# A change to a kernel

A Trainium2 kernel in Tile for eight cores. Each change is traced through the code before it is run; then its result is given, and at the end why.

## The inputs

From the reference program:

~~~python
kernel_name = 'mk_conv_attn_hybrid_d2_conv_nchw512_r2_1d8b85'
~~~

The reference program's inputs, by name, type and shape, before any split over the cores:

~~~text
x: bfloat16 [8, 256, 32, 32]
L0_conv_gn_w: bfloat16 [256]
L0_conv_gn_b: bfloat16 [256]
L0_conv_w_qkv: bfloat16 [768, 256]
L0_conv_b_qkv: bfloat16 [768]
L0_conv_w_proj: bfloat16 [256, 256]
L0_conv_b_proj: bfloat16 [256]
L1_attn_Wqk: bfloat16 [256, 512]
L1_attn_bqk: bfloat16 [512]
L1_attn_lepe_w: bfloat16 [256, 1, 3]
L1_attn_lepe_b: bfloat16 [256]
L1_ffn_fc1_w: bfloat16 [1024, 256]
L1_ffn_fc1_b: bfloat16 [1024]
L1_ffn_fc2_w: bfloat16 [128, 1024]
L1_ffn_fc2_b: bfloat16 [128]
~~~

## The kernel

This version passes the check below. Lines that stand in the diff are not repeated here, as marked.

~~~python
import math
import numpy as np
import ml_dtypes
from concourse import mybir
from concourse.libnrt import (
    TRN2_NUM_CORES_PER_NODE,
    PhysicalAddress,
    get_dma_mask_from_physical,
    logical_to_physical_core_id,
)
BF = mybir.dt.bfloat16
F32 = mybir.dt.float32
# ... lines 13 to 19 stand in the diff
    p = np.arange(128)
    parts = {}
    parts["ident"] = np.eye(128)
    parts["gn"] = (p[:, None] // 8 == p[None, :] // 8) / 8.0
    c = np.eye(256) - 1.0 / 256
    parts["cen"] = np.concatenate([c[:128], c[128:]], axis=1)
    n, m = 128, 256
    pos = np.linspace(0.0, 1.0, m, dtype=np.float32) * np.float32(n - 1)
    i0 = np.clip(np.floor(pos).astype(np.int32), 0, n - 2)
    w = pos - i0
    g = np.zeros((m, m))
    ch = np.arange(m)
    for cp in range(m):
        g[cp, ch // 2 == i0[cp]] += 0.5 * (1 - w[cp])
        g[cp, ch // 2 == i0[cp] + 1] += 0.5 * w[cp]
    parts["g"] = np.concatenate([g[:128], g[128:]], axis=1)
    parts["e"] = 0.5 * (ch[None, :] // 2 == p[:, None])
    parts["pair"] = -0.25 * (p[:, None] // 2 == p[None, :] // 2)
    parts["mask"] = 1.0 * (p[:, None] // 32 == p[None, :] // 32)
    rot = np.zeros((128, 128))
    for d in range(128):
        if d % 32 < 16:
            rot[d, d + 16] = -1.0
        else:
            rot[d, d - 16] = 1.0
    parts["rot"] = rot
    parts["rott"] = rot.T
    inv = 1.0 / 10000.0 ** (np.arange(0, 32, 2) / 32.0)
    t = np.arange(1024)
    ang = t[:, None] * inv[None, :]
    parts["cosc"] = np.cos(ang).T[p % 16]
    parts["sinc"] = np.sin(ang).T[p % 16]
    parts["cost"] = np.cos(ang).reshape(8, 128, 16).transpose(1, 0, 2).reshape(128, 128)
    parts["sint"] = np.sin(ang).reshape(8, 128, 16).transpose(1, 0, 2).reshape(128, 128)
    off = 0
    cols = {}
    for k, v in parts.items():
        cols[k] = (off, v.shape[1])
        off += v.shape[1]
    arr = np.concatenate([v.astype(np.float32) for v in parts.values()], axis=1)
    return np.ascontiguousarray(arr.astype(ml_dtypes.bfloat16)), cols
def kernel(tc, ins, outs):
    nc = tc.nc
    out = outs[0]
    arr, cols = _consts()
    cdram = nc.inline_tensor(arr, name="hyb_consts")
    scale = 1.0 / math.sqrt(32.0)
    with (
        tc.sbuf_pool(name="const", bufs=1) as cp,
        tc.sbuf_pool(name="big", bufs=1) as bp,
        tc.sbuf_pool(name="work", bufs=2) as wp,
        tc.psum_pool(name="ps", bufs=1) as pp,
    ):
        def ps(nm, tag="s"):
            return pp.tile([128, 1024], F32, name=nm, tag=tag, bufs=3 if tag == "s" else 1)
        res = bp.tile([128, 2, 2, 512], BF, name="res")
# ... lines 76 to 97 stand in the diff
        bv = cp.tile([128, 256], BF, name="bv")
        nc.vector.memset(bv[:], 0.0)
        nc.gpsimd.dma_start(
# ... lines 101 to 191 stand in the diff
                for h in range(2):
# ... lines 193 to 289 stand in the diff
            for m in range(2):
                mm(pv[:, 0:512], lhsT=onem[:], rhs=sq[:, m * 512:(m + 1) * 512], start=(m == 0), stop=(m == 1))
            rs = wp.tile([128, 512], F32, name="rs")
            nc.scalar.activation(out=rs[:], in_=pv[:, 0:512], func=ACT.Ln, bias=epsc[:, 0:1])
# ... lines 294 to 326 stand in the diff
                tok = 1 + n * 512 + t * 128
                o = pk[:, t * 256:(t + 1) * 256]
                for k in range(2):
                    mm(o, lhsT=y1[:, k, tok:tok + 128], rhs=wqk[:, k, 256:512], start=(k == 0), stop=False)
# ... lines 331 to 345 stand in the diff
        mask = C("mask")
        pkv = ps("pkv", "a")
        for m in range(2):
            ms = slice(m * 128, (m + 1) * 128)
            for i, (l, rr) in enumerate(((kt, None), (kc, vv), (ks, vv))):
                o = pkv[:, m * 512 + i * 128:m * 512 + (i + 1) * 128]
                for t in range(8):
                    mm(o, lhsT=l[:, t, ms], rhs=onek[:] if rr is None else rr[:, t, ms], start=(t == 0), stop=(t == 7))
            nc.vector.tensor_mul(out=bd[:, m, :], in0=pkv[:, m * 512:m * 512 + 128], in1=mask)
            for i in range(2):
                nc.vector.scalar_tensor_tensor(out=ab[:, m, i, :], in0=pkv[:, m * 512 + (1 + i) * 128:m * 512 + (2 + i) * 128], scalar=1.0 / 1024, in1=mask, op0=ALU.mult, op1=ALU.mult)
        pm = ps("pm")
        for m in range(2):
            o = pm[:, m * 512:m * 512 + 128]
            mm(o, lhsT=ident, rhs=ab[:, m, 0, :], start=True, stop=False)
            mm(o, lhsT=C("rott"), rhs=ab[:, m, 1, :], start=False, stop=True)
            o = pm[:, m * 512 + 128:m * 512 + 256]
# ... lines 363 to 368 stand in the diff
        for n in range(2):
# ... lines 370 to 414 stand in the diff
                mm(o, lhsT=C("pair"), rhs=sp[:, m, ns], start=True, stop=False)
                for b in range(8):
                    mm(o, lhsT=w2e[:, b, m * 128:(m + 1) * 128], rhs=hg[:, b, :], start=False, stop=(b == 7))
                nc.vector.scalar_tensor_tensor(
                    out=res[:, n, m, :].rearrange("p (i two) -> p i two", two=2),
                    in0=o.unsqueeze(2).to_broadcast([128, 256, 2]),
                    scalar=fb[:, m:m + 1],
                    in1=w2[:, m, H[n]].rearrange("p (i two) -> p i two", two=2),
                    op0=ALU.add, op1=ALU.add,
                )
        ov = out.rearrange("r (m p) h w -> p r m (h w)", p=128)
        with tc.collective(replica_groups=[list(range(8))], shared_outs=[obuf[:]], sems=2) as cc:
            for arm in tc.SwitchCoreId([mybir.EngineType.Pool, mybir.EngineType.SP], n=TRN2_NUM_CORES_PER_NODE):
                me = arm.logical % 8
                node = arm.node_id_4
                root = logical_to_physical_core_id(arm.logical - me, node)
                pa = PhysicalAddress.from_phys(root, node_id=node)
                mask_ = get_dma_mask_from_physical(arm.pa.phys, root)
                if not me:
                    cc.wait_entry_barrier(synchronizes=[obuf[:]])
                for n in range(2):
                    if me:
                        cc.remote_dma(
                            obuf[:, n, me].rearrange("p m c -> p (m c)"),
                            res[:, n].rearrange("p m c -> p (m c)"),
                            remote_sem=cc.sems[n], pid=pa.pnc, routing_id=pa.rid, dma_engine_mask=mask_,
                        )
                    else:
                        nc.sync.dma_start(out=ov[:, 0, :, H[n]], in_=res[:, n])
                        inc = 0
                        for r in range(1, 8):
                            sp_ = logical_to_physical_core_id(arm.logical + r, node)
                            inc += bin(get_dma_mask_from_physical(sp_, root)).count("1")
                        cc.wait_inc(cc.sems[n], inc, acquire=[obuf[:, n]])
                        for r in range(1, 8):
                            nc.sync.dma_start(out=ov[:, r, :, H[n]], in_=obuf[:, n, r])
~~~

## The check

Each version is built for the chip and then run in the instruction-level simulator with its race detector on. The run must end, and the outputs must be finite and agree with the reference within bounds. A version can fail by a data race, a semaphore race, a deadlock, NaN or inf, wrong values, a read of memory that it has not written, or a refusal by the build. The simulator fills memory that was never written with NaN and refuses most reads of bytes that still belong to an earlier tile. Tile gives a tile its slot at its first write; tiles of one tag take their slots in the order in which the code first writes them, while other ready work may be reordered; a deadlock over slots is found when the kernel is built. The race detector takes semaphore waits and drains, with what follows from them, as order. Queue order serves between TensorE's matmuls and transposes, except in the row-tile case below; on another engine it does not order a compute instruction's write after an earlier compute instruction's read, whatever the distance. It also counts as data races, when nothing orders them, two engines on one PSUM bank and 32-partition quadrant, reads included; two matmuls from different row tiles of one tiling mode into one bank and quadrant; and two Pool instructions in which different Q7 cores both read or both write the same 16 partitions, the cores being counted from each operand's start partition. A wait on an engine's compute instruction covers its earlier compute instructions. Most reads of SBUF or PSUM bytes last written under another tensor's name are refused, padding included.

## Change 1, to the kernel above

~~~diff
--- before.py
+++ after.py
@@ -13,7 +13,7 @@
 ACT = mybir.ActivationFunctionType
 ALU = mybir.AluOpType
 AX = mybir.AxisListType
-_CONST_COLS = {}
+NWARM = 12
 def input_shard_spec():
     return {"x": (("core_a", "core_b", "hbm"), None, None, None)}
 def _consts():
@@ -76,22 +76,20 @@
         obuf = bp.tile([128, 2, 8, 2, 512], BF, name="obuf")
         xs = bp.tile([128, 2, 1024], BF, name="xs", tag="sh_xs")
         xin = ins["x"][0].rearrange("(m p) h w -> p m (h w)", p=128)
-        nc.sync.dma_start(out=xs[:, 0, :], in_=xin[:, 0, :])
-        nc.scalar.dma_start(out=xs[:, 1, :], in_=xin[:, 1, :])
         cst = cp.tile([128, arr.shape[1]], BF, name="cst")
-        early = cols["cen"][0]
-        nc.gpsimd.dma_start(out=cst[:, :early], in_=cdram[:, :early])
         wq = bp.tile([128, 6, 256], BF, name="wq")
-        nc.sync.dma_start(out=wq[:], in_=ins["L0_conv_w_qkv"].rearrange("(b p) c -> p b c", p=128))
-        def C(name, a=0, b=None):
-            o, n = cols[name]
-            return cst[:, o + a:o + (n if b is None else b)]
         st = cp.tile([16, 128], BF, name="st")
         two = lambda k: ins[k].rearrange("(a b) -> a b", b=128)
         bqkv = ins["L0_conv_b_qkv"].rearrange("(g h w) -> g h w", g=2, w=96)
         st3 = st[:].rearrange("r (h w) -> r h w", w=32)
+        early = cols["cen"][0]
+        nc.sync.dma_start(out=xs[:, 0, :], in_=xin[:, 0, :])
+        nc.scalar.dma_start(out=xs[:, 1, :], in_=xin[:, 1, :])
+        nc.sync.dma_start(out=cst[:, :early], in_=cdram[:, :early])
         nc.scalar.dma_start(out=st[0:2, :], in_=two("L0_conv_gn_w"))
+        nc.sync.dma_start(out=wq[:], in_=ins["L0_conv_w_qkv"].rearrange("(b p) c -> p b c", p=128))
         nc.scalar.dma_start(out=st[2:4, :], in_=two("L0_conv_gn_b"))
+        nc.scalar.preload_act_table_set("natural_log_exp_and_others")
         for g in range(2):
             nc.gpsimd.dma_start(out=st3[4 + g:5 + g], in_=bqkv[g:g + 1, :, 0:32])
             nc.gpsimd.dma_start(out=st3[6 + g:7 + g], in_=bqkv[g:g + 1, :, 32:64])
@@ -101,91 +99,86 @@
             out=bv[0:1, :].rearrange("p (h w) -> p h w", w=32),
             in_=ins["L0_conv_b_qkv"].rearrange("(o h w) -> o h w", o=1, w=96)[:, :, 64:96],
         )
-        nc.scalar.dma_start(out=st[8:10, :], in_=two("L0_conv_b_proj"))
-        nc.scalar.dma_start(out=st[10:12, :], in_=two("L1_attn_lepe_b"))
-        nc.scalar.dma_start(out=st[12:13, :], in_=two("L1_ffn_fc2_b"))
-        lw = cp.tile([2, 384], BF, name="lw")
-        nc.scalar.dma_start(out=lw[:], in_=ins["L1_attn_lepe_w"].rearrange("(a b) o k -> a (b o k)", a=2))
-        wpj = bp.tile([128, 2, 256], BF, name="wpj")
-        nc.sync.dma_start(out=wpj[:], in_=ins["L0_conv_w_proj"].rearrange("(b p) c -> p b c", p=128))
-        nc.sync.dma_start(out=cst[:, early:], in_=cdram[:, early:])
-        wqk = bp.tile([128, 2, 512], BF, name="wqk")
-        nc.sync.dma_start(out=wqk[:], in_=ins["L1_attn_Wqk"].rearrange("(b p) c -> p b c", p=128))
-        f1 = bp.tile([128, 8, 256], BF, name="f1", tag="sh_f1")
-        nc.sync.dma_start(out=f1[:], in_=ins["L1_ffn_fc1_w"].rearrange("(b p) c -> p b c", p=128))
-        f2 = bp.tile([128, 1024], BF, name="f2")
-        nc.sync.dma_start(out=f2[:], in_=ins["L1_ffn_fc2_w"][:, :])
-        bk = cp.tile([128, 512], BF, name="bk")
-        nc.vector.memset(bk[:], 0.0)
-        nc.scalar.dma_start(out=bk[0:1, :], in_=ins["L1_attn_bqk"].rearrange("(o c) -> o c", o=1))
-        f1b = cp.tile([128, 1024], BF, name="f1b")
-        nc.vector.memset(f1b[:], 0.0)
-        nc.scalar.dma_start(out=f1b[0:1, :], in_=ins["L1_ffn_fc1_b"].rearrange("(o c) -> o c", o=1))
-        nc.scalar.preload_act_table_set("natural_log_exp_and_others")
+        nc.sync.dma_start(out=st[8:10, :], in_=two("L0_conv_b_proj"))
+        nc.sync.dma_start(out=st[10:12, :], in_=two("L1_attn_lepe_b"))
+        nc.sync.dma_start(out=st[12:13, :], in_=two("L1_ffn_fc2_b"))
         ones = cp.tile([128, 512], BF, name="ones")
         nc.vector.memset(ones[:], 1.0)
         onem = cp.tile([128, 128], BF, name="onem")
         nc.vector.memset(onem[:], 1.0 / 256)
         onek = cp.tile([128, 128], BF, name="onek")
         nc.vector.memset(onek[:], 1.0 / 1024)
+        epsc = cp.tile([128, 3], F32, name="epsc")
+        nc.vector.memset(epsc[:, 0:2], 1e-5)
+        nc.vector.memset(epsc[:, 2:3], 1e-6)
+        bk = cp.tile([128, 512], BF, name="bk")
+        nc.vector.memset(bk[:], 0.0)
+        def C(name, a=0, b=None):
+            o, n = cols[name]
+            return cst[:, o + a:o + (n if b is None else b)]
         ident = C("ident")
         mm = nc.tensor.matmul
-        colp = ps("colp")
-        mm(colp[:, 0:13], lhsT=st[0:13, :], rhs=ident[0:13, 0:13], start=True, stop=True)
-        lw3 = lw[:].rearrange("a (b k) -> a b k", k=3)
-        for j in range(3):
-            mm(colp[:, 13 + 2 * j:15 + 2 * j], lhsT=lw3[:, :, j], rhs=ident[0:2, 0:2], start=True, stop=True)
-        col = cp.tile([128, 24], F32, name="col")
-        nc.vector.tensor_copy(out=col[:, 0:19], in_=colp[:, 0:19])
-        wT = bp.tile([128, 2, 3, 256], BF, name="wT")
-        for k in range(2):
-            wtp = ps("wtp")
-            for b in range(6):
-                mm(wtp[:, b * 128:(b + 1) * 128], lhsT=wq[:, b, k * 128:(k + 1) * 128], rhs=ident, start=True, stop=True)
-            src = wtp[:, 0:768].rearrange("p (h j w) -> p h j w", j=3, w=32)
-            for j in range(3):
-                dst = wT[:, k, j, :].rearrange("p (h w) -> p h w", w=32)
-                if j == 2:
-                    nc.scalar.copy(out=dst, in_=src[:, :, j, :])
-                else:
-                    nc.vector.tensor_copy(out=dst, in_=src[:, :, j, :])
+        warm = ps("warm")
+        for i in range(NWARM):
+            mm(warm[:, 0:512], lhsT=ones[:, 0:128], rhs=ones[:], start=True, stop=True)
         s6 = wp.tile([128, 2, 2, 6], F32, name="s6", bufs=1)
         mv = wp.tile([128, 2, 2], F32, name="mv", bufs=1)
-        s4 = wp.tile([128, 2, 2], F32, name="s4", bufs=1)
         gnf = cp.tile([128, 128], F32, name="gnf")
         nc.gpsimd.tensor_copy(out=gnf[:], in_=C("gn"))
         for m in range(2):
             for h in range(2):
                 nc.vector.bn_stats(out=s6[:, m, h, :], in_=xs[:, m, h * 512:(h + 1) * 512])
             nc.vector.bn_aggr(out=mv[:, m, :], in_=s6[:, m, :, :].rearrange("p a b -> p (a b)"))
-        nc.vector.tensor_copy(out=s4[:, 0, :], in_=mv[:, :, 0])
-        nc.vector.tensor_mul(out=s4[:, 1, :], in0=mv[:, :, 0], in1=mv[:, :, 0])
-        nc.vector.tensor_add(out=s4[:, 1, :], in0=s4[:, 1, :], in1=mv[:, :, 1])
+            nc.vector.scalar_tensor_tensor(out=mv[:, m, 1:2], in0=mv[:, m, 0:1], scalar=mv[:, m, 0:1], in1=mv[:, m, 1:2], op0=ALU.mult, op1=ALU.add)
         gp = ps("gp")
-        mm(gp[:, 0:4], lhsT=gnf[:], rhs=s4[:].rearrange("p a b -> p (a b)"), start=True, stop=True)
-        gs = wp.tile([128, 4], F32, name="gs", bufs=1)
-        nc.vector.tensor_copy(out=gs[:], in_=gp[:, 0:4])
+        mm(gp[:, 0:4], lhsT=gnf[:], rhs=mv[:].rearrange("p a b -> p (a b)"), start=True, stop=True)
+        gs = wp.tile([128, 2, 2], F32, name="gs", bufs=1)
+        nc.vector.tensor_copy(out=gs[:].rearrange("p a b -> p (a b)"), in_=gp[:, 0:4])
         gv = wp.tile([128, 2], F32, name="gv", bufs=1)
-        nc.vector.tensor_mul(out=gv[:], in0=gs[:, 0:2], in1=gs[:, 0:2])
-        nc.vector.tensor_sub(out=gv[:], in0=gs[:, 2:4], in1=gv[:])
-        epsc = cp.tile([128, 3], F32, name="epsc")
-        nc.vector.memset(epsc[:, 0:2], 1e-5)
-        nc.vector.memset(epsc[:, 2:3], 1e-6)
+        nc.vector.tensor_mul(out=gv[:], in0=gs[:, :, 0], in1=gs[:, :, 0])
+        nc.vector.tensor_sub(out=gv[:], in0=gs[:, :, 1], in1=gv[:])
         nc.scalar.activation(out=gv[:], in_=gv[:], func=ACT.Ln, bias=epsc[:, 0:1])
         nc.scalar.activation(out=gv[:], in_=gv[:], func=ACT.Exp, scale=-0.5)
+        col = cp.tile([128, 24], F32, name="col")
+        colp = ps("colp")
+        mm(colp[:, 0:13], lhsT=st[0:13, :], rhs=ident[0:13, 0:13], start=True, stop=True)
+        nc.vector.tensor_copy(out=col[:, 0:13], in_=colp[:, 0:13])
+        wT = bp.tile([128, 2, 3, 256], BF, name="wT")
+        for k in range(2):
+            wtp = ps("wtp")
+            for b in range(6):
+                mm(wtp[:, b * 128:(b + 1) * 128], lhsT=wq[:, b, k * 128:(k + 1) * 128], rhs=ident, start=True, stop=True)
+            src = wtp[:, 0:768].rearrange("p (h j w) -> p j h w", j=3, w=32)
+            nc.scalar.copy(out=wT[:, k].rearrange("p j (h w) -> p j h w", w=32), in_=src)
         gA = wp.tile([128, 2], F32, name="gA", bufs=1)
         gB = wp.tile([128, 2], F32, name="gB", bufs=1)
         nc.vector.tensor_mul(out=gA[:], in0=gv[:], in1=col[:, 0:2])
-        nc.vector.tensor_mul(out=gB[:], in0=gs[:, 0:2], in1=gA[:])
+        nc.vector.tensor_mul(out=gB[:], in0=gs[:, :, 0], in1=gA[:])
         nc.vector.tensor_sub(out=gB[:], in0=col[:, 2:4], in1=gB[:])
         xn = bp.tile([128, 2, 1024], BF, name="xn", tag="sh_xn")
         for m in range(2):
             nc.vector.tensor_scalar(out=xn[:, m, :], in0=xs[:, m, :], scalar1=gA[:, m:m + 1], scalar2=gB[:, m:m + 1], op0=ALU.mult, op1=ALU.add)
+        wpj = bp.tile([128, 2, 256], BF, name="wpj")
+        wqk = bp.tile([128, 2, 512], BF, name="wqk")
+        f1 = bp.tile([128, 8, 256], BF, name="f1", tag="sh_f1")
+        f2 = bp.tile([128, 1024], BF, name="f2")
+        lw = cp.tile([2, 384], BF, name="lw")
+        st2 = cp.tile([8, 128], BF, name="st2")
+        nc.sync.dma_start(out=cst[:, early:], in_=cdram[:, early:])
+        nc.sync.dma_start(out=wpj[:], in_=ins["L0_conv_w_proj"].rearrange("(b p) c -> p b c", p=128))
+        nc.sync.dma_start(out=f1[:], in_=ins["L1_ffn_fc1_w"].rearrange("(b p) c -> p b c", p=128))
+        nc.sync.dma_start(out=f2[:], in_=ins["L1_ffn_fc2_w"][:, :])
+        nc.sync.dma_start(out=lw[:], in_=ins["L1_attn_lepe_w"].rearrange("(a b) o k -> a (b o k)", a=2))
+        nc.sync.dma_start(out=st2[:], in_=two("L1_ffn_fc1_b"))
+        nc.sync.dma_start(out=bk[0:1, :], in_=ins["L1_attn_bqk"].rearrange("(o c) -> o c", o=1))
+        nc.sync.dma_start(out=wqk[:], in_=ins["L1_attn_Wqk"].rearrange("(b p) c -> p b c", p=128))
         xb = bp.tile([128, 2, 1024], BF, name="xb")
-        for m in range(2):
-            nc.gpsimd.tensor_scalar(out=xb[:, m, :], in0=xs[:, m, :], scalar1=col[:, 8 + m:9 + m], scalar2=1.0, op0=ALU.add, op1=ALU.mult)
-        qk = bp.tile([128, 2, 2, 1024], BF, name="qk")
-        vt = bp.tile([128, 8, 256], BF, name="vt")
+        xbl = bp.tile([128, 2, 1024], BF, name="xbl")
+        qk = bp.tile([128, 2, 2, 1024], BF, name="qk", tag="sh_qk")
+        kf = bp.tile([128, 2, 1024], BF, name="kf", tag="sh_kf")
+        vt = bp.tile([128, 8, 256], BF, name="vt", tag="sh_vt")
+        fac = cp.tile([128, 2], F32, name="fac")
+        flag = cp.tile([128, 2], F32, name="flag")
         def proj_qk(g):
             for j in range(2):
                 p = ps("pqk")
@@ -193,97 +186,189 @@
                     for k in range(2):
                         mm(p[:, h * 512:(h + 1) * 512], lhsT=wT[:, k, j, g * 128:(g + 1) * 128], rhs=xn[:, k, h * 512:(h + 1) * 512], start=(k == 0), stop=(k == 1))
                 bias = col[:, 4 + 2 * j + g:5 + 2 * j + g]
-                if j == 0:
-                    nc.vector.tensor_scalar(out=qk[:, j, g, :], in0=p[:], scalar1=bias, scalar2=scale, op0=ALU.add, op1=ALU.mult)
+                if j == 0 or g == 1:
+                    nc.vector.tensor_scalar(out=qk[:, j, g, :], in0=p[:], scalar1=bias, scalar2=scale if j == 0 else 1.0, op0=ALU.add, op1=ALU.mult)
                 else:
                     nc.scalar.activation(out=qk[:, j, g, :], in_=p[:], func=ACT.Identity, bias=bias)
+        def proj_v():
+            for tt in range(2):
+                p = ps("pv", "a")
+                for t in range(4):
+                    sl = p[:, t * 256:(t + 1) * 256]
+                    tok = (tt * 4 + t) * 128
+                    for k in range(2):
+                        mm(sl, lhsT=xn[:, k, tok:tok + 128], rhs=wT[:, k, 2, :], start=(k == 0), stop=False)
+                    mm(sl, lhsT=ones[:, 0:128], rhs=bv[:], start=False, stop=True)
+                nc.vector.tensor_copy(out=vt[:, tt * 4:tt * 4 + 4, :], in_=p[:].rearrange("p (t c) -> p t c", c=256))
+        def bound(g):
+            nq = wp.tile([128, 2], F32, name="nq")
+            for j in range(2):
+                q2 = wp.tile([128, 1024], BF, name="q2")
+                nc.gpsimd.tensor_mul(out=q2[:], in0=qk[:, j, g, :], in1=qk[:, j, g, :])
+                p = ps("pn")
+                for h in range(2):
+                    mm(p[:, h * 512:(h + 1) * 512], lhsT=C("mask"), rhs=q2[:, h * 512:(h + 1) * 512], start=True, stop=True)
+                nc.vector.tensor_reduce(out=nq[:, j:j + 1], in_=p[:], axis=AX.X, op=ALU.max)
+            b2 = wp.tile([128, 2], F32, name="b2")
+            nc.vector.tensor_scalar(out=b2[:, 0:1], in0=nq[:, 0:1], scalar1=nq[:, 1:2], scalar2=4096.0 / 6084.0, op0=ALU.mult, op1=ALU.mult)
+            nc.vector.tensor_scalar(out=flag[:, g:g + 1], in0=b2[:, 0:1], scalar1=4096.0, scalar2=1.0, op0=ALU.is_gt, op1=ALU.mult)
+            nc.vector.tensor_scalar(out=b2[:, 0:1], in0=b2[:, 0:1], scalar1=4096.0, scalar2=1.0, op0=ALU.max, op1=ALU.mult)
+            nc.vector.reciprocal(out=b2[:, 1:2], in_=b2[:, 0:1])
+            nc.vector.tensor_scalar(out=fac[:, g:g + 1], in0=b2[:, 1:2], scalar1=4096.0, scalar2=1.0, op0=ALU.mult, op1=ALU.mult)
+            nc.vector.tensor_scalar(out=kf[:, g, :], in0=qk[:, 1, g, :], scalar1=fac[:, g:g + 1], scalar2=1.0, op0=ALU.mult, op1=ALU.mult)
         proj_qk(0)
-        for tt in range(2):
-            p = ps("pv", "a" if tt == 0 else "s")
-            for t in range(4):
-                sl = p[:, t * 256:(t + 1) * 256]
-                tok = (tt * 4 + t) * 128
-                for k in range(2):
-                    mm(sl, lhsT=xn[:, k, tok:tok + 128], rhs=wT[:, k, 2, :], start=(k == 0), stop=False)
-                mm(sl, lhsT=ones[:, 0:128], rhs=bv[:], start=False, stop=True)
-            nc.vector.tensor_copy(out=vt[:, tt * 4:tt * 4 + 4, :], in_=p[:].rearrange("p (t c) -> p t c", c=256))
-        proj_qk(1)
         a_sb = bp.tile([128, 2, 1024], BF, name="a_sb")
-        for g in range(2):
-            pa = ps("pa", "a")
-            for j in range(8):
-                z4 = wp.tile([128, 4], F32, name="z4", bufs=3)
-                nm = wp.tile([128, 4], F32, name="nm", bufs=3)
-                es = []
+        def scores(ksrc, g, j, hh):
+            s = ps("sc")
+            r = slice(32 * hh, 32 * hh + 32)
+            for h in range(2):
+                mm(s[:, h * 512:(h + 1) * 512], lhsT=ksrc[r, j * 128:(j + 1) * 128], rhs=qk[r, 0, g, h * 512:(h + 1) * 512], start=True, stop=True)
+            return s
+        def exps(g, j, exact, accum):
+            e4 = wp.tile([128, 4, 1024], BF, name="e4", bufs=3)
+            z4 = wp.tile([128, 4], F32, name="z4", bufs=3)
+            nm = wp.tile([128, 4], F32, name="nm", bufs=3) if exact else None
+            for hh in range(4):
+                s = scores(qk[:, 1, g, :] if exact else kf[:, g, :], g, j, hh)
+                kw = {}
+                if exact:
+                    nc.vector.tensor_reduce(out=nm[:, hh:hh + 1], in_=s[:], axis=AX.X, op=ALU.max, negate=True)
+                    kw["bias"] = nm[:, hh:hh + 1]
+                if accum:
+                    kw["accum_out"] = z4[:, hh:hh + 1]
+                nc.scalar.activation(out=e4[:, hh, :], in_=s[:], func=ACT.Exp, **kw)
+            if not accum:
+                h1 = wp.tile([128, 4, 512], BF, name="h1", tag="w4", bufs=3)
+                nc.vector.tensor_add(out=h1[:], in0=e4[:, :, 0:512], in1=e4[:, :, 512:1024])
+                nc.vector.tensor_add(out=h1[:, :, 0:256], in0=h1[:, :, 0:256], in1=h1[:, :, 256:512])
+                nc.vector.tensor_add(out=h1[:, :, 0:128], in0=h1[:, :, 0:128], in1=h1[:, :, 128:256])
+                nc.vector.tensor_reduce(out=z4[:], in_=h1[:, :, 0:128], axis=AX.X, op=ALU.add)
+            rz = wp.tile([128, 4], F32, name="rz", bufs=3)
+            nc.vector.reciprocal(out=rz[:], in_=z4[:])
+            vn = wp.tile([128, 4, 32], BF, name="vn", bufs=3)
+            nc.vector.tensor_tensor(out=vn[:], in0=vt[:, j, g * 128:(g + 1) * 128].rearrange("p (h w) -> p h w", w=32), in1=rz[:].unsqueeze(2).to_broadcast([128, 4, 32]), op=ALU.mult)
+            return e4, vn
+        def weigh(pa, j, e4, vn):
+            for h in range(2):
                 for hh in range(4):
-                    s = ps("sc")
-                    r = slice(32 * hh, 32 * hh + 32)
-                    for h in range(2):
-                        mm(s[:, h * 512:(h + 1) * 512], lhsT=qk[r, 1, g, j * 128:(j + 1) * 128], rhs=qk[r, 0, g, h * 512:(h + 1) * 512], start=True, stop=True)
-                    nc.vector.tensor_reduce(out=nm[:, hh:hh + 1], in_=s[:], axis=AX.X, op=ALU.max, negate=True)
-                    e = wp.tile([128, 1024], BF, name="e", bufs=9)
-                    nc.scalar.activation(out=e[:], in_=s[:], func=ACT.Exp, bias=nm[:, hh:hh + 1], accum_out=z4[:, hh:hh + 1])
-                    es.append(e)
-                rz = wp.tile([128, 4], F32, name="rz", bufs=3)
-                nc.vector.reciprocal(out=rz[:], in_=z4[:])
-                vn = wp.tile([128, 4, 32], BF, name="vn", bufs=3)
-                nc.vector.tensor_tensor(out=vn[:], in0=vt[:, j, g * 128:(g + 1) * 128].rearrange("p (h w) -> p h w", w=32), in1=rz[:].unsqueeze(2).to_broadcast([128, 4, 32]), op=ALU.mult)
-                for h in range(2):
-                    for hh in range(4):
-                        mm(pa[32 * hh:32 * hh + 32, h * 512:(h + 1) * 512], lhsT=vn[:, hh, :], rhs=es[hh][:, h * 512:(h + 1) * 512], start=(j == 0), stop=(j == 7), tile_position=(0, 32 * hh), skip_group_check=True)
-            nc.vector.tensor_copy(out=a_sb[:, g, :], in_=pa[:])
+                    mm(pa[32 * hh:32 * hh + 32, h * 512:(h + 1) * 512], lhsT=vn[:, hh, :], rhs=e4[:, hh, h * 512:(h + 1) * 512], start=(j == 0), stop=(j == 7), tile_position=(0, 32 * hh), skip_group_check=True)
         wpT = bp.tile([128, 2, 512], BF, name="wpT")
-        for k in range(2):
+        f1t = bp.tile([128, 2, 1024], BF, name="f1t", tag="sh_f1t")
+        f1e = bp.tile([128, 2, 1024], BF, name="f1e")
+        w2e = bp.tile([128, 8, 256], BF, name="w2e")
+        fb = cp.tile([128, 2], F32, name="fb")
+        fcol = cp.tile([128, 1], BF, name="fcol")
+        dg = cp.tile([128, 3, 2, 128], BF, name="dg")
+        gb = cp.tile([128, 8], F32, name="gb")
+        xbc = bp.tile([128, 2, 1024], BF, name="xbc")
+        def prep_x():
+            for m in range(2):
+                nc.gpsimd.tensor_scalar(out=xb[:, m, :], in0=xs[:, m, :], scalar1=col[:, 8 + m:9 + m], scalar2=1.0, op0=ALU.add, op1=ALU.mult)
+            for m in range(2):
+                nc.gpsimd.tensor_scalar(out=xbl[:, m, :], in0=xb[:, m, :], scalar1=col[:, 10 + m:11 + m], scalar2=1.0, op0=ALU.add, op1=ALU.mult)
+        def prep_small():
+            p = ps("smp")
+            lw3 = lw[:].rearrange("a (b k) -> a b k", k=3)
+            for j in range(3):
+                mm(p[:, 2 * j:2 + 2 * j], lhsT=lw3[:, :, j], rhs=ident[0:2, 0:2], start=True, stop=True)
+            mm(p[:, 8:16], lhsT=st2[:], rhs=ident[0:8, 0:8], start=True, stop=True)
+            nc.vector.tensor_copy(out=col[:, 13:19], in_=p[:, 0:6])
+            nc.vector.tensor_copy(out=gb[:], in_=p[:, 8:16])
+            nc.vector.tensor_copy(out=fcol[:], in_=col[:, 12:13])
+            for m in range(2):
+                mm(p[:, 512 + m:513 + m], lhsT=C("e", m * 128, m * 128 + 128), rhs=fcol[:], start=True, stop=True)
+            nc.vector.tensor_copy(out=fb[:], in_=p[:, 512:514])
+            for j in range(3):
+                for m in range(2):
+                    nc.gpsimd.tensor_scalar(out=dg[:, j, m, :], in0=ident, scalar1=col[:, 13 + 2 * j + m:14 + 2 * j + m], scalar2=1.0, op0=ALU.mult, op1=ALU.mult)
+        def prep_wp(k):
             p = ps("wpp")
             for kk in range(2):
                 mm(p[:, 512:768], lhsT=wpj[:, kk, k * 128:(k + 1) * 128], rhs=C("cen", kk * 256, kk * 256 + 256), start=(kk == 0), stop=(kk == 1))
             for kk in range(2):
                 mm(p[:, kk * 128:(kk + 1) * 128], lhsT=wpj[:, kk, k * 128:(k + 1) * 128], rhs=ident, start=True, stop=True)
-            nc.vector.tensor_copy(out=wpT[:, k, 0:256], in_=p[:, 0:256])
-            nc.vector.tensor_copy(out=wpT[:, k, 256:512], in_=p[:, 512:768])
-        f1t = bp.tile([128, 2, 1024], BF, name="f1t", tag="sh_f1t")
-        for k in range(2):
+            nc.vector.tensor_copy(out=wpT[:, k, :].rearrange("p (a b) -> p a b", a=2), in_=p[:].rearrange("p (a b) -> p a b", a=2)[:, :, 0:256])
+        def prep_f1t(k):
             p = ps("f1p")
             for b in range(8):
                 mm(p[:, b * 128:(b + 1) * 128], lhsT=f1[:, b, k * 128:(k + 1) * 128], rhs=ident, start=True, stop=True)
             nc.vector.tensor_copy(out=f1t[:, k, :], in_=p[:])
-        f1e = bp.tile([128, 2, 1024], BF, name="f1e")
-        for mo in range(2):
+        def prep_f1e(mo):
             p = ps("f1ep")
             for h in range(2):
                 for k in range(2):
                     mm(p[:, h * 512:(h + 1) * 512], lhsT=C("g", k * 256 + mo * 128, k * 256 + mo * 128 + 128), rhs=f1t[:, k, h * 512:(h + 1) * 512], start=(k == 0), stop=(k == 1))
             nc.vector.tensor_copy(out=f1e[:, mo, :], in_=p[:])
-        w2e = bp.tile([128, 8, 256], BF, name="w2e")
-        for hf in range(2):
+        def prep_w2e(hf):
             p = ps("w2p")
             for b in range(4):
                 mm(p[:, b * 256:(b + 1) * 256], lhsT=f2[:, (hf * 4 + b) * 128:(hf * 4 + b + 1) * 128], rhs=C("e"), start=True, stop=True)
             nc.vector.tensor_copy(out=w2e[:, hf * 4:hf * 4 + 4, :], in_=p[:].rearrange("p (b c) -> p b c", c=256))
-        fb = cp.tile([128, 2], F32, name="fb")
-        fcol = cp.tile([128, 1], BF, name="fcol")
-        nc.vector.tensor_copy(out=fcol[:], in_=col[:, 12:13])
-        p = ps("fbp")
-        for m in range(2):
-            mm(p[:, m:m + 1], lhsT=C("e", m * 128, m * 128 + 128), rhs=fcol[:], start=True, stop=True)
-        nc.vector.tensor_copy(out=fb[:], in_=p[:, 0:2])
-        dg = cp.tile([128, 3, 2, 128], BF, name="dg")
-        for j in range(3):
-            for m in range(2):
-                nc.gpsimd.tensor_scalar(out=dg[:, j, m, :], in0=ident, scalar1=col[:, 13 + 2 * j + m:14 + 2 * j + m], scalar2=1.0, op0=ALU.mult, op1=ALU.mult)
+        def prep_xbc(m):
+            p = ps("xbcp")
+            for h in range(2):
+                for k in range(2):
+                    mm(p[:, h * 512:(h + 1) * 512], lhsT=C("cen", k * 256 + m * 128, k * 256 + m * 128 + 128), rhs=xb[:, k, h * 512:(h + 1) * 512], start=(k == 0), stop=(k == 1))
+            nc.vector.tensor_copy(out=xbc[:, m, :], in_=p[:])
         y1 = bp.tile([128, 2, 1026], BF, name="y1")
-        nc.vector.memset(y1[:, :, 0:1], 0.0)
-        nc.vector.memset(y1[:, :, 1025:1026], 0.0)
-        qs_ = bp.tile([128, 2, 1024], BF, name="qs_")
-        qc = bp.tile([128, 2, 1024], BF, name="qc")
-        qn = bp.tile([128, 2, 1024], BF, name="qn")
+        nc.gpsimd.memset(y1[:, :, 0:1], 0.0)
+        nc.gpsimd.memset(y1[:, :, 1025:1026], 0.0)
+        flagi = cp.tile([1, 2], mybir.dt.int32, name="flagi")
+        def prep_flag():
+            p = ps("flp")
+            f16 = cp.tile([128, 2], BF, name="f16")
+            nc.vector.tensor_copy(out=f16[:], in_=flag[:])
+            mm(p[:, 0:2], lhsT=ones[:, 0:128], rhs=f16[:], start=True, stop=True)
+            fs = wp.tile([1, 2], F32, name="fs", bufs=1)
+            nc.vector.tensor_copy(out=fs[:], in_=p[0:1, 0:2])
+            nc.vector.tensor_tensor(out=flagi[:, 0:1], in0=fs[:, 0:1], in1=fs[:, 1:2], op=ALU.add)
+        side = {
+            (0, 0): [proj_v, lambda: bound(0), prep_x],
+            (0, 1): [lambda: proj_qk(1)],
+            (0, 2): [lambda: bound(1)],
+            (0, 3): [prep_small, prep_flag],
+            (0, 4): [lambda: prep_wp(0), lambda: prep_wp(1)],
+            (0, 5): [lambda: prep_f1t(0)],
+            (0, 6): [lambda: prep_f1t(1)],
+            (0, 7): [lambda: prep_xbc(0)],
+            (1, 0): [lambda: prep_xbc(1)],
+            (1, 1): [lambda: prep_f1e(0)],
+            (1, 2): [lambda: prep_f1e(1)],
+            (1, 3): [lambda: prep_w2e(0)],
+            (1, 4): [lambda: prep_w2e(1)],
+        }
+        for g in range(2):
+            prev = None
+            pa = None
+            for j in range(8):
+                exact = (g, j) == (0, 0)
+                cur = exps(g, j, exact, exact or (g, j) == (1, 7))
+                for fn in side.get((g, j), ()):
+                    fn()
+                if prev is not None:
+                    if pa is None:
+                        pa = ps("pa", "a")
+                    weigh(pa, j - 1, *prev)
+                prev = cur
+            weigh(pa, 7, *prev)
+            nc.vector.tensor_copy(out=a_sb[:, g, :], in_=pa[:])
+        bad = nc.values_load(flagi[0:1, 0:1], min_val=0, max_val=256)
+        with tc.If(bad > 0):
+            for g in range(2):
+                pa = ps("pax", "a")
+                for j in range(8):
+                    weigh(pa, j, *exps(g, j, True, True))
+                nc.vector.tensor_copy(out=a_sb[:, g, :], in_=pa[:])
+        qcs = bp.tile([128, 2, 2, 1024], BF, name="qcs", tag="sh_qk")
+        qc, qs_ = qcs[:, 0], qcs[:, 1]
+        qn = bp.tile([128, 2, 1024], BF, name="qn", tag="sh_kf")
         kt = bp.tile([128, 8, 256], BF, name="kt")
         kc = bp.tile([128, 8, 256], BF, name="kc", tag="sh_f1")
         ks = bp.tile([128, 8, 256], BF, name="ks", tag="sh_f1t")
         vv = bp.tile([128, 8, 256], BF, name="vv")
         H = [slice(0, 512), slice(512, 1024)]
         v3 = lambda t: t[:].rearrange("p (m c) -> p m c", m=2)
-        def layer_norm(pc, eps):
+        def rstd(pc):
             sq = wp.tile([128, 1024], BF, name="sq")
             nc.scalar.activation(out=sq[:], in_=pc[:], func=ACT.Square)
             pv = ps("pvar", "a")
@@ -294,33 +379,22 @@
             nc.scalar.activation(out=rs[:], in_=rs[:], func=ACT.Exp, scale=-0.5)
             return rs
         def elu1(dst, src):
-            u = wp.tile([128, 1024], F32, name="u")
+            u = wp.tile([128, 1024], F32, name="u", tag="w4", bufs=3)
             e = wp.tile([128, 1024], BF, name="eu")
             sh = (lambda t: v3(t)) if len(src.shape) == 3 else (lambda t: t[:])
             nc.scalar.activation(out=sh(u), in_=src, func=ACT.Relu, scale=-1.0)
             nc.scalar.activation(out=sh(e), in_=sh(u), func=ACT.Exp, scale=-1.0)
-            nc.vector.scalar_tensor_tensor(out=dst, in0=src, scalar=0.0, in1=sh(e), op0=ALU.max, op1=ALU.add)
-        for n in range(2):
+            nc.vector.scalar_tensor_tensor(out=dst, in0=src, scalar=1.0, in1=sh(e), op0=ALU.add, op1=ALU.max)
+        def ln1(n):
             pc = ps("pc")
             for m in range(2):
                 o = pc[:, m * 512:(m + 1) * 512]
-                for k in range(2):
-                    mm(o, lhsT=C("cen", k * 256 + m * 128, k * 256 + m * 128 + 128), rhs=xb[:, k, H[n]], start=(k == 0), stop=False)
+                mm(o, lhsT=ident, rhs=xbc[:, m, H[n]], start=True, stop=False)
                 for k in range(2):
                     mm(o, lhsT=wpT[:, k, 256 + m * 128:256 + m * 128 + 128], rhs=a_sb[:, k, H[n]], start=False, stop=(k == 1))
-            rs = layer_norm(pc, 0)
-            yv = y1[:, :, 1 + n * 512:1 + n * 512 + 512]
-            nc.vector.tensor_tensor(out=yv, in0=v3(pc), in1=rs[:].unsqueeze(1).to_broadcast([128, 2, 512]), op=ALU.mult)
-            pq = ps("pq")
-            for m in range(2):
-                o = pq[:, m * 512:(m + 1) * 512]
-                for k in range(2):
-                    mm(o, lhsT=wqk[:, k, m * 128:(m + 1) * 128], rhs=yv[:, k, :], start=(k == 0), stop=False)
-                mm(o, lhsT=bk[:, m * 128:(m + 1) * 128], rhs=ones[:], start=False, stop=True)
-            elu1(qn[:, :, H[n]], v3(pq))
-            for m in range(2):
-                nc.vector.tensor_mul(out=qc[:, m, H[n]], in0=qn[:, m, H[n]], in1=C("cosc", n * 512, n * 512 + 512))
-                nc.gpsimd.tensor_mul(out=qs_[:, m, H[n]], in0=qn[:, m, H[n]], in1=C("sinc", n * 512, n * 512 + 512))
+            rs = rstd(pc)
+            nc.vector.tensor_tensor(out=y1[:, :, 1 + n * 512:513 + n * 512], in0=v3(pc), in1=rs[:].unsqueeze(1).to_broadcast([128, 2, 512]), op=ALU.mult)
+        def keys(n):
             pk = ps("pk")
             pv2 = ps("pv2")
             for t in range(4):
@@ -331,15 +405,41 @@
                     mm(pv2[:, t * 256 + k * 128:t * 256 + (k + 1) * 128], lhsT=y1[:, k, tok:tok + 128], rhs=ident, start=True, stop=True)
                 mm(o, lhsT=ones[:, 0:128], rhs=bk[:, 256:512], start=False, stop=True)
             t4 = slice(n * 4, n * 4 + 4)
-            nc.scalar.copy(out=vv[:, t4, :], in_=pv2[:].rearrange("p (t c) -> p t c", c=256))
             elu1(kt[:, t4, :].rearrange("p t c -> p (t c)"), pk[:])
+            nc.vector.tensor_copy(out=vv[:, t4, :], in_=pv2[:].rearrange("p (t c) -> p t c", c=256))
             for t in range(4):
                 tt = n * 4 + t
                 kin = kt[:, tt, :].rearrange("p (h w) -> p h w", w=16)
                 cb = C("cost", tt * 16, tt * 16 + 16).unsqueeze(1).to_broadcast([128, 16, 16])
                 sb = C("sint", tt * 16, tt * 16 + 16).unsqueeze(1).to_broadcast([128, 16, 16])
                 nc.vector.tensor_mul(out=kc[:, tt, :].rearrange("p (h w) -> p h w", w=16), in0=kin, in1=cb)
-                nc.gpsimd.tensor_mul(out=ks[:, tt, :].rearrange("p (h w) -> p h w", w=16), in0=kin, in1=sb)
+                eng = nc.gpsimd if t % 2 == 0 else nc.vector
+                eng.tensor_mul(out=ks[:, tt, :].rearrange("p (h w) -> p h w", w=16), in0=kin, in1=sb)
+        def queries(n):
+            pq = ps("pq")
+            for m in range(2):
+                o = pq[:, m * 512:(m + 1) * 512]
+                for k in range(2):
+                    mm(o, lhsT=wqk[:, k, m * 128:(m + 1) * 128], rhs=y1[:, k, 1 + n * 512:513 + n * 512], start=(k == 0), stop=False)
+                mm(o, lhsT=bk[:, m * 128:(m + 1) * 128], rhs=ones[:], start=False, stop=True)
+            elu1(qn[:, :, H[n]], v3(pq))
+            nc.vector.tensor_mul(out=qc[:, :, H[n]], in0=qn[:, :, H[n]], in1=C("cosc", n * 512, n * 512 + 512).unsqueeze(1).to_broadcast([128, 2, 512]))
+            nc.gpsimd.tensor_mul(out=qs_[:, :, H[n]], in0=qn[:, :, H[n]], in1=C("sinc", n * 512, n * 512 + 512).unsqueeze(1).to_broadcast([128, 2, 512]))
+        uu = bp.tile([128, 2, 1024], BF, name="uu", tag="sh_vt")
+        def resid(n):
+            pu = ps("pu")
+            for m in range(2):
+                o = pu[:, m * 512:(m + 1) * 512]
+                for k in range(2):
+                    mm(o, lhsT=wpT[:, k, m * 128:m * 128 + 128], rhs=a_sb[:, k, H[n]], start=(k == 0), stop=False)
+                for j in range(3):
+                    mm(o, lhsT=dg[:, j, m, :], rhs=y1[:, m, n * 512 + j:n * 512 + j + 512], start=False, stop=(j == 2))
+            nc.vector.tensor_tensor(out=uu[:, :, H[n]], in0=v3(pu), in1=xbl[:, :, H[n]], op=ALU.add)
+        ln1(0)
+        ln1(1)
+        keys(0)
+        keys(1)
+        queries(0)
         M12 = wp.tile([128, 2, 2, 128], BF, name="M12", bufs=1)
         bd = wp.tile([128, 2, 128], BF, name="bd", bufs=1)
         ab = wp.tile([128, 2, 2, 128], BF, name="ab", bufs=1)
@@ -363,6 +463,9 @@
             mm(o, lhsT=C("rot"), rhs=ab[:, m, 0, :], start=True, stop=False)
             mm(o, lhsT=ident, rhs=ab[:, m, 1, :], start=False, stop=True)
             nc.vector.tensor_copy(out=M12[:, m].rearrange("p a b -> p (a b)"), in_=pm[:, m * 512:m * 512 + 256])
+        queries(1)
+        resid(0)
+        resid(1)
         t2 = bp.tile([128, 2, 1024], BF, name="t2", tag="sh_xn")
         w2 = bp.tile([128, 2, 1024], BF, name="w2", tag="sh_xs")
         sp = bp.tile([128, 2, 512], BF, name="sp")
@@ -370,45 +473,39 @@
             pd = ps("pd")
             for m in range(2):
                 mm(pd[:, m * 512:(m + 1) * 512], lhsT=bd[:, m, :], rhs=qn[:, m, H[n]], start=True, stop=True)
-            zl = wp.tile([128, 1024], F32, name="zl", bufs=1)
+            zl = wp.tile([128, 1024], F32, name="zl", tag="w4", bufs=3)
             zb = wp.tile([128, 2, 512], BF, name="zb")
             nc.scalar.activation(out=zl[:], in_=pd[:], func=ACT.Ln, bias=epsc[:, 2:3])
             nc.scalar.activation(out=zb[:], in_=v3(zl), func=ACT.Exp, scale=-1.0)
-            nc.vector.tensor_mul(out=qc[:, :, H[n]], in0=qc[:, :, H[n]], in1=zb[:])
-            nc.vector.tensor_mul(out=qs_[:, :, H[n]], in0=qs_[:, :, H[n]], in1=zb[:])
             pt = ps("pt")
             for m in range(2):
                 o = pt[:, m * 512:(m + 1) * 512]
-                mm(o, lhsT=ident, rhs=xb[:, m, H[n]], start=True, stop=False)
-                for k in range(2):
-                    mm(o, lhsT=wpT[:, k, m * 128:m * 128 + 128], rhs=a_sb[:, k, H[n]], start=False, stop=False)
-                for j in range(3):
-                    mm(o, lhsT=dg[:, j, m, :], rhs=y1[:, m, n * 512 + j:n * 512 + j + 512], start=False, stop=False)
-                mm(o, lhsT=M12[:, m, 0, :], rhs=qc[:, m, H[n]], start=False, stop=False)
+                mm(o, lhsT=M12[:, m, 0, :], rhs=qc[:, m, H[n]], start=True, stop=False)
                 mm(o, lhsT=M12[:, m, 1, :], rhs=qs_[:, m, H[n]], start=False, stop=True)
-                nc.scalar.activation(out=t2[:, m, H[n]], in_=o, func=ACT.Identity, bias=col[:, 10 + m:11 + m])
+            t2n = t2[:, :, H[n]]
+            nc.vector.tensor_tensor(out=t2n, in0=v3(pt), in1=zb[:], op=ALU.mult)
+            nc.vector.tensor_add(out=t2n, in0=t2n, in1=uu[:, :, H[n]])
             pc2 = ps("pc2")
             for m in range(2):
                 for k in range(2):
                     mm(pc2[:, m * 512:(m + 1) * 512], lhsT=C("cen", k * 256 + m * 128, k * 256 + m * 128 + 128), rhs=t2[:, k, H[n]], start=(k == 0), stop=(k == 1))
-            rs = layer_norm(pc2, 0)
+            rs = rstd(pc2)
             y2 = wp.tile([128, 2, 512], BF, name="y2")
             nc.vector.tensor_tensor(out=y2[:], in0=v3(pc2), in1=rs[:].unsqueeze(1).to_broadcast([128, 2, 512]), op=ALU.mult)
+            y2p = y2[:].rearrange("p m (i two) -> p m i two", two=2)
+            nc.vector.tensor_add(out=sp[:, :, n * 256:(n + 1) * 256], in0=y2p[:, :, :, 0], in1=y2p[:, :, :, 1])
             nc.vector.tensor_add(out=w2[:, :, H[n]], in0=t2[:, :, H[n]], in1=y2[:])
-            y2p = y2[:].rearrange("p m (i two) -> p m i two", two=2)
-            nc.gpsimd.tensor_add(out=sp[:, :, n * 256:(n + 1) * 256], in0=y2p[:, :, :, 0], in1=y2p[:, :, :, 1])
         for n in range(2):
             ns = slice(n * 256, (n + 1) * 256)
-            hg = wp.tile([128, 8, 256], BF, name="hg")
+            hg = wp.tile([128, 8, 256], BF, name="hg", tag="w4", bufs=3)
             for hb in range(2):
                 ph = ps("ph")
                 for b in range(4):
                     o = ph[:, b * 256:(b + 1) * 256]
                     bb = hb * 4 + b
                     for k in range(2):
-                        mm(o, lhsT=f1e[:, k, bb * 128:(bb + 1) * 128], rhs=sp[:, k, ns], start=(k == 0), stop=False)
-                    mm(o, lhsT=f1b[:, bb * 128:(bb + 1) * 128], rhs=ones[:, 0:256], start=False, stop=True)
-                nc.scalar.activation(out=hg[:, hb * 4:hb * 4 + 4, :], in_=ph[:].rearrange("p (b c) -> p b c", c=256), func=ACT.Gelu)
+                        mm(o, lhsT=f1e[:, k, bb * 128:(bb + 1) * 128], rhs=sp[:, k, ns], start=(k == 0), stop=(k == 1))
+                    nc.scalar.activation(out=hg[:, bb, :], in_=o, func=ACT.Gelu, bias=gb[:, bb:bb + 1])
             po = ps("po", "a")
             for m in range(2):
                 o = po[:, m * 256:(m + 1) * 256]
~~~

### Trace

1. The diff, hunk by hunk.
- Header: `_CONST_COLS` becomes `NWARM = 12`.
- Loads: `cst[:, :early]` and `wq` move among the queues; the activation table preload moves up.
- Setup: `st[8:13]`, `epsc`, `bk` move; `f1b` goes; tile `warm` (tag "s") is added; group statistics are kept in `mv`; `wT` is evacuated by one copy per `k`; late loads follow `xn`; `st2`, `xbl`, `kf` (tag sh_kf), `fac`, `flag` are new; `qk` and `vt` get tags.
- Attention: `proj_v`, `bound`, `scores`, `exps`, `weigh`, the `prep_*` functions, the table `side`, and a `tc.If` fallback. `e4` has 3 slots of 8 KiB, tag w4 has 3 slots.
- Second block: `qcs` under sh_qk, `qn` under sh_kf, `uu` under sh_vt; `ln1`, `keys`, `queries` replace one loop, `rstd` is `layer_norm` renamed, and `resid` takes matmuls out of the tail loop.
- Tail: `t2` from `pt*zb + uu`; the Gelu bias comes from `gb`.

2. Loads. `st[0:13]` is filled by rows 0:2, 2:4, 4:6 and 6:8 (`4 + g`, `6 + g` for g = 0, 1), 8:10, 10:12 and 12:13, so `lhsT=st[0:13, :]` finds every row. `C("ident")` and `C("gn")` are columns 0:256, which is `early`. The other constants come from `cst[:, early:]`, traced before their readers in the side functions. `bk` is zeroed before row 0 is loaded. `ones` is memset before `warm` reads it.

3. Statistics. Does changing from `s4` to `mv` alter the layout? Column order is now (m, stat): `gs[:, :, 0]` is the mean and `gs[:, :, 1]` the mean square. The `scalar_tensor_tensor` gives mean*mean + var in place at one address. The layouts agree. `epsc` is memset before the `Ln` that uses it.

4. PSUM budget. A `ps` tile is 1024 fp32 = 4 KiB = two banks. Tag "s" takes 3 x 2 = 6 and tag "a" takes 2, in all 8. `warm` is never read, and its 12 matmuls all start a group, so its slot falls free after them. In `prep_wp`, bank 1 holds one two-matmul group and bank 0 two single matmuls; the Trainium skill's page on PSUM says `first_mm` clears bits and not data over the bank, so finished data survive. `prep_small` has only single matmuls. `weigh` keeps four column groups in one bank, on separate quadrants, which that page calls independent. These close.

5. Slots of tag "a". In g = 0 the order of first writes is `pv` tt = 0, `pv` tt = 1, then `pa` at j = 1, because `prev` is None at j = 0. Both `pv` tiles are copied out before `pa` is needed. For g = 1 `pa` follows the copy of the previous one to `a_sb`. `pax`, `pvar`, `pkv` and `po` come later in turn. No cycle appears.

6. Who writes `vt`, and when? Its tile() line writes nothing. The only writer is in `proj_v`: `nc.vector.tensor_copy(out=vt[:, tt * 4:tt * 4 + 4, :], ...)`. `proj_v` is a `def`; it is invoked only through `side[(0, 0)]`. Before the loop the one call made is `proj_qk(0)`, which writes `qk`.

7. First trip by hand, g = 0, j = 0. `exact` is True. The line `cur = exps(g, j, exact, exact or (g, j) == (1, 7))` runs first. Inside, hh = 0..3 issues scores from `qk[:, 1, 0, :]`, `nm`, and the activation with `accum_out=z4`; then `rz`; then `vn` with `in0=vt[:, j, g * 128:(g + 1) * 128]`, that is `vt[:, 0, 0:128]`. Only after `exps` returns does `for fn in side.get((g, j), ()): fn()` call `proj_v`. So the read of `vt[:, 0, 0:128]` is traced before any write of it.

8. Could Tile move the write ahead? Dependencies are tracked from accesses in the order the code makes them: the read stands first, so the later copy is a write after a read and must follow it. Reordering of ready work cannot reverse that pair. Nor does another tile lend valid bytes: `vt` is the first holder of `sh_vt`, `uu` comes much later, and a slot is only given at a first write, which has not happened. The read therefore meets a tile with no written content, on every schedule. `weigh(pa, 0, *prev)` would then carry the contents of `vn` into `pa`.

9. Same question for the other moved readers. `kf[:, 0]` is written by `bound(0)` in (0,0) and first read at (0,1): closed. `proj_qk(1)` at (0,1) precedes `bound(1)` at (0,2), and both precede g = 1. `flag` columns 0 and 1 are written before `prep_flag` at (0,3), and `flagi` before `values_load`. `xb` from `prep_x` precedes `prep_xbc` at (0,7); `f1t` precedes `prep_f1e`; `col[:, 13:19]` is written before `dg` reads it. At (0,1) `exps` reads `vt` after `proj_v`. Only the trip (0,0) is out of order.

10. Numbers in the softmax. An unflagged bound limits |q||k| to sqrt(6084) = 78, and e^78 times 1024 stays below fp32 maximum; a flagged case is scaled by `fac` to below 78 and recomputed in the `If`. No overflow comes from this.

11. Tag reuse later: `qk` is last read in the `If` and `qcs` is first written in `queries(0)`; `kf` to `qn` is likewise; `vt` to `uu` follows the last `exps`. `xs` is last read by `prep_x` and `w2` comes after. Pool operands in the new code are all SBUF, so its PSUM ban is kept. Space: the large tiles come to about 119 KiB, the constants about 15, the work tiles about 62; near 196 KiB, more than 5 KiB under the 208 KiB usable.

12. Weighing. One fault is certain on every schedule: the first `exps` reads `vt` before `proj_v` has written it. It precedes any value comparison, and a NaN would only be its consequence. The forecast is a read of memory never written, met either as the kernel is built or at that read.

Verdict before the run: it reads memory that it has not written, or goes out of bounds (chance of passing: 4 in 100).

### Result

The version read memory that it had not written, or went out of bounds.

~~~text
concourse.bass_interp.WorkerFailure: Worker process crashed during simulation: 1 (exit code 1), 2 (exit code 1), 3 (exit code 1), 4 (exit code 1), 5 (exit code 1), 6 (exit code 1), 7 (exit code 1), 8 (exit code 1)
Worker 1 raised RuntimeError: Attempt to read data for sbuf tensor vt_221 (id: 38) accessed memory that's uninitialized
(The other workers' errors are in this exception's `raised`, and on stderr.)
~~~

## Trying a fix

Steps 6 to 8 found this fault. The tensor `vt_221` in the message is `vt`, whose slice `vt[:, 0, 0:128]` the first `exps` reads before `proj_v` runs. A repair must trace `proj_v` before that trip; calling it after `proj_qk(0)` keeps everything else.

~~~diff
--- before.py
+++ after.py
@@ -218,4 +218,5 @@
             nc.vector.tensor_scalar(out=kf[:, g, :], in0=qk[:, 1, g, :], scalar1=fac[:, g:g + 1], scalar2=1.0, op0=ALU.mult, op1=ALU.mult)
         proj_qk(0)
+        proj_v()
         a_sb = bp.tile([128, 2, 1024], BF, name="a_sb")
         def scores(ksrc, g, j, hh):
@@ -324,5 +325,5 @@
             nc.vector.tensor_tensor(out=flagi[:, 0:1], in0=fs[:, 0:1], in1=fs[:, 1:2], op=ALU.add)
         side = {
-            (0, 0): [proj_v, lambda: bound(0), prep_x],
+            (0, 0): [lambda: bound(0), prep_x],
             (0, 1): [lambda: proj_qk(1)],
             (0, 2): [lambda: bound(1)],
~~~

Both passes of `proj_v` now write all eight blocks of `vt` before any `vn` reads them, and its inputs `xn`, `wT`, `bv` and `ones` stand earlier. Tag "a" keeps its order of two `pv` tiles, then `pa`; no space is added. Left over are faults hidden behind the early stop: the runtime `If`, the bf16 partial sums in `h1`, and the rewritten second block. Their printed orders and ranges look sound. Chance of passing: 85 in 100.

The patched version passed the check.

The run confirms that filling `vt` before the loop ends the failure and that the check met no second fault behind it. Whether the run took the branch `with tc.If(bad > 0):` is not printed, so the pass need not speak for its body; nothing was run on a chip. The patch cures. It gives up the place of `proj_v` behind the first trip's scores. "Must trace `proj_v` before that trip" is too strong: only the `vn` multiply reads `vt`, so the call could stand inside the trip, before that read. No other place needs mending.

## Why change 1 failed

The deciding rule is the check's: a version can fail by a read of memory that it has not written. The order comes from the code. In the original kernel the `pv` loop filled `vt` before the attention loop began.

On a chip the multiply would take leftover SBUF bytes, and `weigh` would add them into `pa` and `a_sb`: wrong results (not run).

The trace in hindsight. Steps 6 to 8 decided it and hold. The result settles the doubt left in step 12: the program was built, and the read was refused in simulation.

Two side statements are false and a third is loose. Step 1 says "`cst[:, :early]` and `wq` move among the queues"; `cst` goes from the Pool queue to sync, but `wq` stays on sync and only changes place. Step 11 says "the work tiles about 62"; the printed shapes give 63.25 KiB before the tiles smaller than 128 bytes per partition, so the total is about 197 KiB, still below 208. Step 11 also says "`kf` to `qn` is likewise", but the `If` calls `exps` with `exact` True and so reads `qk`; `kf` is last read in trip (1, 7), still before `queries(0)` writes `qn`. None of these touches the finding.

No step rested on left-out lines.

To carry over. When a straight-line producer is deferred into a per-iteration side table, run the iterations by hand up to the one whose entry holds the producer, and check that no consumer of its output is traced before that entry is called.
